# A change to a kernel

A Trainium2 kernel in raw Bass. Each change is traced through the code before it is run; then its result is given, and at the end why.

## The inputs

The reference program's inputs, by name, type and shape:

~~~text
x: float32 [4, 2048, 512]
ctx_1024: float32 [4, 154, 512]
g_xattn: float32 [1]
g_ffn: float32 [1]
L0_xattn_Wq: float32 [512, 512]
L0_xattn_Wk: float32 [512, 512]
L0_xattn_Wv: float32 [512, 512]
L0_xattn_Wo: float32 [512, 512]
L0_ffn_W_r: float32 [512, 512]
L0_ffn_W_k: float32 [512, 512]
L0_ffn_W_v: float32 [512, 512]
L0_ffn_mu_r: float32 [512]
L0_ffn_mu_k: float32 [512]
~~~

## The kernel

This version passes the check below. Parts that the changes do not touch are left out, as marked.

~~~python
from contextlib import ExitStack
import concourse.bass as bass
from concourse import mybir
F32 = mybir.dt.float32
F32R = mybir.dt.float32r
F16 = mybir.dt.float16
ALU = mybir.AluOpType
ACT = mybir.ActivationFunctionType
AX = mybir.AxisListType
HI, LO = 0, 1
PRODUCTS = ((HI, HI), (HI, LO), (LO, HI))
def flamingo_block(nc, x, ctx_columns, g_xattn, g_ffn, Wq, Wk, Wv, Wo, W_r, W_k, W_v, mu_r, mu_k, out):
    B, T, D = x.shape
    H = 16
    DH = D // H
    P = 128
    C = D // P
    G = H // 4
    N = 512
    TT = N // P
    BLOCKS = B * T // N
    PER_BATCH = T // N
    S = 154
# ... lines 24 to 26 left out
    EPS = 1e-5
# ... lines 28 to 34 left out
    with ExitStack() as ctx:
        def sb(name, shape, dt):
            return ctx.enter_context(nc.sbuf_tensor(name, shape, dt))
        def psum(name):
            return ctx.enter_context(nc.psum_tensor(name, [P, 512], F32))
        def sem(name):
            return ctx.enter_context(nc.semaphore(name))
        def as_loaded(name):
            with nc.sbuf_tensor(f"{name}_loaded", [P, 2, C, N], F32) as whole:
                return whole[:, LO, :, :]
        def parts(name):
            return as_loaded(name), sb(name, [P, 2, C, N], F32R)
        (WqT_loaded, WqT), (WoT_loaded, WoT), (WrT_loaded, WrT), (WkT2_loaded, WkT2), (WvT2_loaded, WvT2) = (
            parts(n) for n in ("WqT", "WoT", "WrT", "WkT2", "WvT2"))
# ... lines 49 to 51 left out
        with nc.sbuf_tensor("x2_before", [P, C * N], F32), nc.sbuf_tensor("x2", [P, C, N + 1], F32) as x2:
            pass
        buf2 = sb("buf2", [P, 2, C, N], F32R)
        sb("x2_end", [P, 2 * C], F32)
        buf3_loaded, buf3 = parts("buf3")
        buf4 = sb("buf4", [P, 2, C, N], F32R)
        k_all = sb("k_all", [P, G, S], F32R)
        k_low = sb("k_low", [P, G, P], F32R)
        k_tail = sb("k_tail", [P, 2, G, 4, TAIL], F32R)
        v_main = sb("v_main", [P, 2, D], F16)
        v_tail = sb("v_tail", [P, 2, G, 4, TAIL], F16)
        ones_main = sb("ones_main", [P, DH], F16)
        ones_tail = sb("ones_tail", [P, 4, DH], F16)
        xa = sb("xa", [P, TT, D], F32)
        x1 = sb("x1", [P, TT, D], F32)
        pq = sb("pq", [P, 5, 2, N], F16)
        place = sb("place", [P, 8, N], F32)
        mm = sb("mm", [P, TT, P], F32)
        mT = sb("mT", [P, N], F32R)
        tail_rows = sb("tail_rows", [P, B], F32)
        ident = sb("ident", [P, P], F32)
        negsel = sb("negsel", [P, G, P], F32R)
        mask = sb("mask", [P, 1], F32)
        minus_half = sb("minus_half", [P, 1], F32)
        flag = sb("flag", [P, BLOCKS], F32)
        carry = sb("carry", [P, C], F32)
        mu = sb("mu", [P, 2, C], F32)
# ... lines 79 to 84 stand in the diff
        nm = sb("nm", [P, 2, TT], F32)
        nb = sb("nb", [P, 2, TT], F32)
        eps = sb("eps", [P, 1], F32)
        recip = sb("recip", [P, N // 32], F32)
        k2 = (place[:, 0, :], place[:, 1, :])
        th = (place[:, 4, :], place[:, 2, :])
        kept = place[:, 3, :]
        attn32 = place[:, 5, :]
        diff = place[:, 4:8, :]
        xn2 = (xa[:, 0, :], xa[:, 1, :])
        q32 = (xa[:, 2, :], xa[:, 3, :], xa[:, 2, :], xa[:, 3, :])
        xk_end, xr_end = xnT, buf4
        k2_end = [place[:, c % 2, N // 2 * (c // 2):N // 2 * (c // 2 + 1)] for c in range(C)]
        th_end = [buf3_loaded[:, t, :] for t in range(TT)]
        s_bank = [psum(f"s_bank{n}") for n in range(4)]
        o_bank, d_bank = psum("o_bank"), psum("d_bank")
        g_bank = [psum(f"g_bank{n}") for n in range(2)]
# ... lines 102 to 122 left out
        x1_loaded = [sem(f"x1_loaded{t}") for t in range(TT)]
        out_stored = [sem(f"out_stored{t}") for t in range(TT)]
        bn_ready, mean_ready, var_eps_ready, rstd_ready, norm_ready = (
            [sem(f"{n}{which}") for which in (1, 2)]
            for n in ("bn_ready", "mean_ready", "var_eps_ready", "rstd_ready", "norm_ready"))
        dve_small = sem("dve_small")
        xn1_ready = sem("xn1_ready")
        xn2_ready = sem("xn2_ready")
        xT_done, xT_hi, xT_lo = sem("xT_done"), sem("xT_hi"), sem("xT_lo")
        q_done, q_hi, q_copied, q_lo = sem("q_done"), sem("q_hi"), sem("q_copied"), sem("q_lo")
        max_done = sem("max_done")
        reduced = sem("reduced")
        mT_done, mT_ready = sem("mT_done"), sem("mT_ready")
        scores_done = sem("scores_done")
        p_hi, p_full, p_lo = sem("p_hi"), sem("p_full"), sem("p_lo")
        av_done = sem("av_done")
        d_turned, recip_ready, recip_spread, attn32_ready = (
            sem(n) for n in ("d_turned", "recip_ready", "recip_spread", "attn32_ready"))
        attn_hi, attn_lo = sem("attn_hi"), sem("attn_lo")
        wo_done, x1_ready = sem("wo_done"), sem("x1_ready")
        x2_done, x2_ready = sem("x2_done"), sem("x2_ready")
# ... lines 144 to 149 stand in the diff
        xk_lo, xr_lo = sem("xk_lo"), sem("xr_lo")
        k_done, k2_ready, k2_hi, k2_lo = (sem(n) for n in ("k_done", "k2_ready", "k2_hi", "k2_lo"))
        relu_ready = [sem("relu01_ready"), sem("relu23_ready")]
        out_last = sem("out_last")
        r_done, th_ready, v_done, u_ready, out_ready = (sem(n) for n in ("r_done", "th_ready", "v_done", "u_ready", "out_ready"))
        SCORE_UNITS = G * 5
        score_bank = [s_bank[n % 4] for _ in range(G) for n in range(5)]
        ROUNDS = [[(g, t) for t in range(3)] for g in range(3)] + [[(g, 3) for g in range(3)], [(3, t) for t in range(3)], [(3, 3)]]
        MAX_UNITS = 4 * len(ROUNDS)
        LAST = BLOCKS - 1
        xT_bank = [d_bank, s_bank[1], s_bank[2], s_bank[3]]
        x2_bank = [(o_bank, d_bank)[t % 2] for t in range(TT)]
        mT_bank = o_bank
        xk_bank = [(o_bank, d_bank)[c % 2] for c in range(C)]
        xr_bank = [d_bank, d_bank, o_bank, d_bank]
        K_BANK = R_BANK = V_BANK = WO_BANK = [g_bank[n] for n in (0, 1, 0, 1)]
        HALF = N // 2
        K_END = s_bank[0:2] + s_bank[3:4] + g_bank[0:1]
        R_END = [g_bank[1], d_bank, g_bank[1], d_bank]
        V_END = [s_bank[2], o_bank, s_bank[0], s_bank[1]]
        V3_END = s_bank[2]
        MIX_END = [s_bank[2], o_bank]
        X2_END = [o_bank, d_bank, d_bank, d_bank]
        Q_BANK = [g_bank[n] for n in (1, 0, 1, 0)]
        K_LOADS, V_LOADS, FIRST_TAILS = 7, 5, 5
        early = ((Wk, buf1, buf1_loaded), (Wq, WqT, WqT_loaded), (Wv, buf2, buf2_loaded))
        late = ((Wo, WoT, WoT_loaded), (W_k, WkT2, WkT2_loaded), (W_v, WvT2, WvT2_loaded), (W_r, WrT, WrT_loaded))
        weights = early + late
        gate_of = {len(early): gate[:, 2:3], len(early) + 2: gate[:, 3:4]}
        EARLY_UNITS, ALL_UNITS = C * len(early), C * len(weights)
        def units(n):
            return range(C * n, C * n + C)
        ctx_loaded_at, ctx_parts = (buf3_loaded, xnT_loaded), (buf3, xnT)
        TILES, FIRST_TILE = (2, 3), (0, 2)
        KV = [(0, "k", g) for g in range(G)] + [(0, "v", m) for m in range(2)] + [
            (1, "k", 0), (1, "k", 1), (1, "v", 0), (1, "k", 2), (1, "v", 1), (1, "k", 3), (1, "v", 2)]
        KV_UNITS, FIRST_LATER = len(KV), G + 2
        LATER_STORES = [16 * (B - 1) if kind == "k" else 16 for _, kind, _ in KV[G + 2:]]
        kv_bank = s_bank[0:3] + s_bank[0:1] + [o_bank, d_bank] + [g_bank[n % 2] for n in range(7)]
        k_stage = place[:, 0:3, :].rearrange("p a n -> p (a n)").bitcast(F32R).rearrange("p (h s n) -> p h s n", h=2, s=2)
        first_keys = x1[:, :, :].bitcast(F32R).rearrange("p a n -> p (a n)").rearrange("p (s g n) -> p s g n", s=2, g=G)
        def v_stage(m):
# ... lines 192 to 204 left out
        def half(h):
            return slice(HALF * h, HALF * h + HALF)
        def halves(h):
            return LAST * C + C * h
# ... lines 209 to 214 left out
        def _(sp):
            def load_weight(u, signal):
                sp.dma_start(w_loaded(u), weights[u // C][0][P * (u % C):P * (u % C) + P, :]).then_inc(signal, 16)
            def load_ctx(item):
                first, last = P * FIRST_TILE[item], P * (FIRST_TILE[item] + TILES[item])
                sp.dma_start(ctx_loaded_at[item][:, :, 0:last - first],
                             ctx_columns[:, first:last].rearrange("(c p) n -> p c n", p=P)).then_inc(ctx_loaded[item], 16)
# ... lines 222 to 252 left out
            def load_x1(i, t):
                sp.dma_start(x1[:, t, :], x_tiles[i, t]).then_inc(x1_loaded[t], 16)
# ... lines 255 to 270 left out
            def store_out(i, t):
                sp.wait_ge(out_ready, i * TT + t + 1)
                sp.dma_start(out_tiles[i, t], x1[:, t, :] if t < TT - 1 else kept).then_inc(out_stored[t], 16)
            def keep_x1(i):
                later(sp, out_stored[TT - 1], 16 * i)
                sp.wait_ge(xn2_last, i + 1)
                sp.dma_start(kept, x1[:, TT - 1, :]).then_inc(x1_kept, 16)
# ... lines 278 to 299 left out
            def step(i, ffn, pre):
                if pre:
# ... lines 302 to 328 left out
                if pre:
# ... lines 330 to 334 left out
                if pre:
# ... lines 336 to 340 left out
            with sp.Fori(1, BLOCKS - 1) as i:
                step(i, True, True)
            step(BLOCKS - 1, True, False)
            for t in range(TT - 1):
                store_out(BLOCKS - 1, t)
            sp.wait_ge(out_last, 1)
            sp.dma_start(out_tiles[BLOCKS - 1, TT - 1], kept).then_inc(out_stored[TT - 1], 16)
            for t in range(TT):
                sp.wait_ge(out_stored[t], 16 * BLOCKS)
        @block.gpsimd
        def _(pool):
# ... lines 352 to 368 left out
                                         base=-OVER, pattern=[[-DH, 4], [0, DH]], channel_multiplier=1))
            link(nc.gpsimd.affine_select(out=ones_tail[:, :, :], in_=ones_tail[:, :, :], compare_op=ALU.is_ge, fill=0.0,
                                         base=DH - 1, pattern=[[DH, 4], [0, DH]], channel_multiplier=-1))
            link(nc.gpsimd.memset(tail_rows[:, :], 1.0))
            link(nc.gpsimd.affine_select(out=tail_rows[:, :], in_=tail_rows[:, :], compare_op=ALU.is_ge, fill=0.0,
                                         base=-OVER, pattern=[[-DH, B]], channel_multiplier=1))
            nc.gpsimd.affine_select(out=tail_rows[:, :], in_=tail_rows[:, :], compare_op=ALU.is_ge, fill=0.0,
                                    base=DH - 1, pattern=[[DH, B]], channel_multiplier=-1).then_inc(tails_ready, 1)
            pool.wait_ge(heads_ready, 1)
            link(nc.gpsimd.memset(eps[:, :], EPS))
            pool.wait_ge(ident_ready, 1)
            link(nc.gpsimd.memset(flag[:, 0:BLOCKS:PER_BATCH], 0.0))
            link(nc.gpsimd.memset(carry[:, :], 0.0))
            link(nc.gpsimd.memset(mm[:, :, :], 0.0))
            link(nc.gpsimd.memset(k_tail[:].bitcast(F32), 0.0))
            nc.gpsimd.memset(v_tail[:, :, :, :, :], 0.0).then_inc(consts_ready, 1)
# ... lines 385 to 392 stand in the diff
                    return
                pool.wait_ge(rstd_ready[which], n)
                nc.gpsimd.tensor_tensor(nb[:, which, t:t + 1], nm[:, which, t:t + 1], rstd[:, which, t:t + 1], ALU.mult).then_inc(norm_ready[which], 1)
            def first_column(i):
                later(pool, r_done, i * TT)
                later(pool, carry_ready, i)
                nc.gpsimd.tensor_tensor(x2[:, :, 0], carry[:, :], flag[:, bass.ds(i, 1)].to_broadcast([P, C]), ALU.mult).then_inc(x2_first, 1)
            def difference(i, t):
                pool.wait_ge(x2_ready, i * TT + t + 1)
                if t == 0:
                    pool.wait_ge(x2_first, i + 1)
                    pool.wait_ge(attn_hi, (i + 1) * G)
                tokens, before = slice(1 + P * t, 1 + P * t + P), slice(P * t, P * t + P)
                nc.gpsimd.tensor_tensor(diff[:, :, before], x2[:, :, tokens], x2[:, :, before], ALU.subtract).then_inc(diff_ready, 1)
            def q_low(i, g):
                pool.wait_ge(q_copied, i * G + g + 1)
                nc.gpsimd.tensor_tensor(buf4[:, LO, g, :], q32[g], buf4[:, HI, g, :].bitcast(F32), ALU.subtract).then_inc(q_lo, 1)
            def k2_square(i, c):
                wait_relu(pool, i, c)
                nc.gpsimd.tensor_tensor(k2[c % 2], k2[c % 2], k2[c % 2], ALU.mult).then_inc(k2_ready, 1)
# ... lines 413 to 415 left out
            def attn_low(i, g):
                pool.wait_ge(attn_hi, i * G + g + 1)
                nc.gpsimd.tensor_tensor(buf3[:, LO, g, :], attn32, buf3[:, HI, g, :].bitcast(F32), ALU.subtract).then_inc(attn_lo, 1)
            def output(i, t):
# ... lines 420 to 422 left out
                rows = x1[:, t, :] if t < TT - 1 else kept
                nc.gpsimd.tensor_tensor(rows, th[t % 2], rows, ALU.add).then_inc(out_ready, 1)
# ... lines 425 to 461 left out
            def step(i, ffn, pre):
                if ffn:
                    k2_parts(i - 1)
                if pre:
                    norm(0, i + 1, 0)
                    norm(0, i + 1, 1)
                for g in range(1, G):
# ... lines 469 to 471 left out
                    if pre:
# ... lines 473 to 475 left out
                if pre:
# ... lines 477 to 483 left out
                if not pre:
# ... lines 485 to 497 left out
            with pool.Fori(1, BLOCKS - 1) as i:
                step(i, True, True)
            step(BLOCKS - 1, True, False)
            output(LAST - 1, TT - 1)
            norm(1, LAST, 0)
            norm(1, LAST, 1)
            difference(LAST, 0)
            norm(1, LAST, 2)
            difference(LAST, 2)
            norm(1, LAST, 3)
            difference(LAST, 3)
            for h in range(2):
                for c in range(C):
                    n = halves(h) + c + 1
                    pool.wait_ge(relu_ready[0], 2 * LAST + C * h + c + 1)
                    nc.gpsimd.tensor_tensor(k2_end[c], k2_end[c], k2_end[c], ALU.mult).then_inc(k2_ready, 1)
                    pool.wait_ge(k2_hi, n)
                    nc.gpsimd.tensor_tensor(buf1[:, LO, c, half(h)], k2_end[c], buf1[:, HI, c, half(h)].bitcast(F32),
                                            ALU.subtract).then_inc(k2_lo, 1)
            for t in range(TT - 1):
                pool.wait_ge(u_ready, LAST * TT + t + 2)
                nc.gpsimd.tensor_tensor(x1[:, t, :], th_end[t], x1[:, t, :], ALU.add).then_inc(out_ready, 1)
        @block.scalar
        def _(act):
# ... lines 522 to 563 left out
            def norm2(i, t, pre):
                if t >= 2:
                    act.wait_ge(x2_done, i * TT + t - 1)
                elif pre:
                    act.wait_ge(xT_done, (i + 1) * TT + t + 1)
                act.wait_ge(norm_ready[1], i * (TT - 1) + t + 1)
                nc.scalar.activation(xn2[t % 2], x1[:, t, :], ACT.Identity, bias=nb[:, 1, t:t + 1],
# ... lines 571 to 611 left out
            def attn_high(i, g):
                act.wait_ge(attn32_ready, i * G + g + 1)
                high(buf3[:, HI, g, :], attn32, attn_hi)
# ... lines 615 to 628 left out
            def xk_high(i, c):
                mix_high(i, buf3, c, xk_bank, xk_mixed, xk_hi)
# ... lines 631 to 656 left out
            def step(i, ffn, pre):
# ... lines 658 to 682 left out
                for g in range(1, G):
# ... lines 684 to 688 left out
                    if pre and g == 3:
# ... lines 690 to 699 left out
                    if pre:
                        for t in ((0, 1), (2, 3), ())[g - 1]:
                            norm1(i + 1, t)
                if pre:
# ... lines 704 to 706 left out
                if not pre:
# ... lines 708 to 713 left out
                for t in range(TT):
                    if t < TT - 1:
                        norm2(i, t, pre)
                    x2_copy(i, t)
                if pre:
# ... lines 719 to 722 left out
            with act.Fori(1, BLOCKS - 1) as i:
                step(i, True, True)
            step(BLOCKS - 1, True, False)
            def end_high(dst, h, c, mixed_ready, hi_ready):
                act.wait_ge(mixed_ready, halves(h) + c + 1)
                high(dst[:, HI, c, half(h)], MIX_END[c % 2][:, half(h)], hi_ready)
# ... lines 729 to 732 left out
            def end_relu(h, c):
# ... lines 734 to 736 left out
                nc.scalar.activation(k2_end[c], K_END[c][:, half(h)], ACT.Relu).then_inc(relu_ready[0], 1)
            def end_k2_high(h, c):
                act.wait_ge(k2_ready, halves(h) + c + 1)
                high(buf1[:, HI, c, half(h)], k2_end[c], k2_hi)
            def end_tanh(t):
                act.wait_ge(r_done, LAST * TT + t + 1)
                nc.scalar.activation(th_end[t], R_END[t][:, :], ACT.Tanh, scale=0.5).then_inc(th_ready, 1)
            def end_x2_copy(t):
                act.wait_ge(x2_done, LAST * TT + t + 1)
                later(act, r_done, LAST * TT)
                nc.scalar.activation(x2[:, :, 1 + P * t:1 + P * t + P],
                                     X2_END[t][:, :].rearrange("p (c n) -> p c n", c=C), ACT.Copy).then_inc(x2_ready, 1)
            norm2(LAST, 0, False)
            norm2(LAST, 1, False)
# ... lines 751 to 753 left out
            norm2(LAST, 2, False)
# ... lines 755 to 777 left out
        def _(dve):
# ... lines 779 to 782 left out
            def weight_low(units):
                for u in units:
                    dve.wait_ge(w_hi, u + 1)
                    if u // C in gate_of:
                        nc.vector.scalar_tensor_tensor(w_part(u, LO), w_loaded(u), gate_of[u // C], w_part(u, HI).bitcast(F32),
                                                       ALU.mult, ALU.subtract).then_inc(w_lo, 1)
# ... lines 789 to 795 left out
            def kv_low_part(u):
                dve.wait_ge(kv_hi, u + 1)
                if KV[u] == (0, "v", 0):
                    nc.vector.scalar_tensor_tensor(kv_place(u, LO), kv_product(u), mask[:, :], kv_place(u, HI),
                                                   ALU.mult, ALU.subtract).then_inc(kv_lo, 1)
# ... lines 801 to 804 left out
            def moments(which, i, t, src):
                nc.vector.bn_stats(stats[:, which, t, :], src).then_inc(bn_ready[which], 1)
                dve.wait_ge(bn_ready[which], i * TT + t + 1)
                nc.vector.tensor_scalar(nm[:, which, t:t + 1], stats[:, which, t, 1:2], stats[:, which, t, 4:5], -0.5,
                                        ALU.add, ALU.mult).then_inc(mean_ready[which], 1)
                nc.vector.bn_aggr(mv[:, which, t, :], stats[:, which, t, :]).then_inc(mean_ready[which], 1)
# ... lines 811 to 827 left out
            def xT_low(i, t):
                dve.wait_ge(xT_hi, i * TT + t + 1)
                cols = slice(P * t, P * t + P)
                src = xT_bank[t][:, :].rearrange("p (c n) -> p c n", c=C)
                nc.vector.tensor_tensor(xnT[:, LO, :, cols], src, xnT[:, HI, :, cols].bitcast(F32), ALU.subtract).then_inc(xT_lo, 1)
            def reduce_max(i, r, heads=range(4)):
                (g, t), pairs = ROUNDS[r][0], len(ROUNDS[r])
                for j in heads:
                    if r == j == 0:
                        later(dve, mT_done, i)
                    dve.wait_ge(max_done, i * MAX_UNITS + 4 * r + j + 1)
                    scores = s_bank[j][:, 0:S * pairs].rearrange("p (n s) -> p n s", n=pairs)
                    column = TAIL * j + g
                    maxima = mm[:, t:t + pairs, column] if ROUNDS[r][-1][1] > t else mm[:, t, column:column + pairs]
                    nc.vector.reduce_max(maxima, scores, AX.X).then_inc(reduced, 1)
# ... lines 843 to 845 left out
            def attend(i, g):
# ... lines 847 to 857 left out
                dve.wait_ge(recip_spread, n)
                nc.vector.tensor_tensor(attn32, o_bank[:, :], attn32, ALU.mult).then_inc(attn32_ready, 1)
            def k_relu(i, c, bank=K_BANK):
                dve.wait_ge(k_done, i * C + c + 1)
                dve.wait_ge(k2_lo, i * C + c - 1)
                nc.vector.tensor_scalar(k2[c % 2], bank[c][:, :], 0.0, None, ALU.max).then_inc(relu_ready[1], 1)
            def gated(i, t, bank):
                dve.wait_ge(th_ready, i * TT + t + 1)
                dve.wait_ge(v_done, i * TT + t + 1)
                nc.vector.scalar_tensor_tensor(th[t % 2], th[t % 2], 1.0, bank[:, :], ALU.add, ALU.mult).then_inc(u_ready, 1)
            def residual(i, t, whole=True):
                dve.wait_ge(x1_loaded[t], 16 * (i + 1))
                dve.wait_ge(wo_done, i * TT + t + 1)
                nc.vector.tensor_tensor(x1[:, t, :], WO_BANK[t][:, :], x1[:, t, :], ALU.add).then_inc(x1_ready, 1)
                if whole:
                    moments2(i, t)
# ... lines 874 to 879 stand in the diff
                dve.wait_ge(x2_done, i * TT + t - 1)
                nc.vector.tensor_scalar(xn2[t % 2], x1[:, t, :], mv[:, 1, t, 0:1], rstd[:, 1, t:t + 1],
                                        ALU.subtract, ALU.mult).then_inc(xn2_last, 1)
            def difference_last(i, half):
                if half == 0:
                    dve.wait_ge(diff_ready, (i + 1) * (TT - 1))
                    dve.wait_ge(x2_half, i + 1)
                else:
                    dve.wait_ge(x2_ready, (i + 1) * TT)
                chunks = slice(2 * half, 2 * half + 2)
                nc.vector.tensor_tensor(diff[:, chunks, N - P:N], x2[:, chunks, N - P + 1:N + 1], x2[:, chunks, N - P:N],
                                        ALU.subtract).then_inc(diff_last[half], 1)
            def keep_carry(i):
                dve.wait_ge(x2_ready, (i + 1) * TT)
                dve.wait_ge(x2_first, i + 1)
                nc.vector.tensor_copy(carry[:, :], x2[:, :, N]).then_inc(carry_ready, 1)
            def mix_k(i, c):
# ... lines 897 to 900 left out
                nc.vector.scalar_tensor_tensor(xk_bank[c][:, :], diff[:, c, :], mu[:, 1, c:c + 1], x2[:, c, 0:N], ALU.mult, ALU.add).then_inc(xk_mixed, 1)
            def mix_r(i, c, queries=True):
# ... lines 903 to 908 left out
                nc.vector.scalar_tensor_tensor(xr_bank[c][:, :], diff[:, c, :], mu[:, 0, c:c + 1], x2[:, c, 0:N], ALU.mult, ALU.add).then_inc(xr_mixed, 1)
# ... lines 910 to 914 left out
            def xk_low(i, c):
                mix_low(i, buf3, c, xk_bank, xk_hi, xk_lo)
# ... lines 917 to 920 left out
            nc.vector.tensor_scalar(gate[:, 2:3], gate_tanh[:, 0:1], 1.0, None, ALU.mult).then_inc(dve_small, 1)
            nc.vector.tensor_scalar(gate[:, 3:4], gate_tanh[:, 1:2], 0.5, None, ALU.mult).then_inc(dve_small, 1)
# ... lines 923 to 928 left out
            def step(i, ffn, pre):
# ... lines 930 to 958 left out
                if pre:
                    moments1(i + 1, 0)
                    moments1(i + 1, 1)
                for g in range(1, G):
# ... lines 963 to 969 left out
                    if pre and g == 3:
# ... lines 971 to 980 left out
                    if pre and g == 1:
                        moments1(i + 1, 2)
                        moments1(i + 1, 3)
                if pre:
                    for t in range(1, TT):
                        xT_low(i + 1, t)
                attend(i, G - 1)
                if not pre:
                    return
                reduce_max(i + 1, 0)
                if not ffn:
                    weight_low(units(5)[:2])
                reduce_max(i + 1, 1)
                if not ffn:
                    weight_low(units(5)[2:])
                reduce_max(i + 1, 2)
                residual(i, 0)
                reduce_max(i + 1, 3, (0, 1))
# ... lines 999 to 1005 stand in the diff
                difference_last(i, 1)
                mix_k(i, 1)
                xk_low(i, 0)
                if ffn:
                    gated(i - 1, TT - 1, V_BANK[TT - 1])
                xk_low(i, 1)
                mix_k(i, 2)
                mix_k(i, 3)
                xk_low(i, 2)
                xk_low(i, 3)
                keep_carry(i)
            step(0, False, True)
            with dve.Fori(1, BLOCKS - 1) as i:
                step(i, True, True)
            step(BLOCKS - 1, True, False)
            def end_difference(part):
                dve.wait_ge(x2_ready, LAST * TT + 2)
# ... lines 1023 to 1025 left out
            def end_mix(h, c, m, column, mixed_ready):
                dve.wait_ge(diff_ready, LAST * (TT - 1) + (1, 3)[h])
                dve.wait_ge(diff_last[c // 2], LAST + 1)
# ... lines 1029 to 1032 left out
                nc.vector.scalar_tensor_tensor(MIX_END[c % 2][:, half(h)], diff[:, c, half(h)], mu[:, column, c:c + 1],
                                               x2[:, c, half(h)], ALU.mult, ALU.add).then_inc(mixed_ready, 1)
# ... lines 1035 to 1038 left out
            def end_low(dst, h, c, hi_ready, lo_ready):
                dve.wait_ge(hi_ready, halves(h) + c + 1)
                low(dst[:, LO, c, half(h)], MIX_END[c % 2][:, half(h)], dst[:, HI, c, half(h)], lo_ready)
# ... lines 1042 to 1044 left out
                end_low(xr_end, h, c, xr_hi, xr_lo)
            def end_gated(t):
                dve.wait_ge(th_ready, LAST * TT + t + 1)
                dve.wait_ge(v_done, LAST * TT + t + 1)
                nc.vector.scalar_tensor_tensor(th_end[t], th_end[t], 1.0, V_END[t][:, :], ALU.add, ALU.mult).then_inc(u_ready, 1)
            gated(LAST - 1, TT - 1, V3_END)
            for t in range(3):
                residual(LAST, t)
            end_difference(0)
            end_k_mix(0, 0)
            end_difference(1)
            end_k_mix(0, 1)
            end_k_low(0, 0)
            residual(LAST, 3, False)
            end_k_low(0, 1)
            end_k_mix(0, 2)
# ... lines 1061 to 1067 stand in the diff
            norm2_last(LAST)
            end_r_low(0, 1)
            end_r_mix(0, 2)
            end_r_mix(0, 3)
            end_r_low(0, 2)
            end_r_low(0, 3)
            for mix, rest in ((end_k_mix, end_k_low), (end_r_mix, end_r_low)):
                for c in (0, 2):
                    mix(1, c)
                    mix(1, c + 1)
                    rest(1, c)
                    rest(1, c + 1)
            for t in range(TT):
                end_gated(t)
            dve.wait_ge(x1_kept, 16 * BLOCKS)
            dve.wait_ge(u_ready, BLOCKS * TT + 1)
            nc.vector.tensor_tensor(kept, th_end[TT - 1], kept, ALU.add).then_inc(out_last, 1)
        @block.tensor
        def _(pe):
            def product(dst, stationary, moving, chunks, before=None):
                for c in range(chunks):
                    if before:
                        before(c)
                    for n, (s, m) in enumerate(PRODUCTS):
                        ins = nc.tensor.matmul(dst, stationary(s, c), moving(m, c), start=(c, n) == (0, 0),
                                               stop=(c, n) == (chunks - 1, len(PRODUCTS) - 1))
                return ins
# ... lines 1095 to 1098 left out
            def cols(n):
                return slice(P * n, P * n + P)
            def rows(j):
                return slice(DH * j, DH * j + DH)
            def keys_or_values(u, before=None):
                item, kind, n = KV[u]
                if u == 0:
                    pe.wait_ge(ctx_lo, TILES[0])
                elif u == 3:
                    pe.wait_ge(kv_lo, 1)
                elif u == G:
                    pe.wait_ge(w_lo_pool, C)
                elif u == FIRST_LATER:
                    pe.wait_ge(ctx_lo_pool, TILES[1])
                    pe.wait_ge(q_copied, G)
                elif u > FIRST_LATER + 1:
                    pe.wait_ge(kv_lo, u - 1)
                if kind == "k":
                    product(kv_product(u), lambda s, c: buf1[:, s, c, cols(n)], lambda m, c: ctx_parts[item][:, m, c, 0:P * TILES[item]], C,
                            (lambda c: pe.wait_ge(w_lo, c + 1)) if u == 0 else None).then_inc(kv_done, 1)
                else:
                    product(kv_product(u), lambda s, c: ctx_parts[item][:, s, c, cols(n)], lambda m, c: buf2[:, m, c, :], C,
                            before).then_inc(kv_done, 1)
            for u in range(G):
                keys_or_values(u)
            def xT(i, t, loop):
                pe.wait_ge(xn1_ready, i * TT + t + 1)
                if loop and t == 0:
                    pe.wait_ge(attn32_ready, i * G - 1)
                elif loop:
                    pe.wait_ge(p_lo, i * SCORE_UNITS - 4 + t)
                transposed(xT_bank[t], [xa[:, t, cols(c)] for c in range(C)]).then_inc(xT_done, 1)
            def maxima(i, r):
                if r == 0:
                    pe.wait_ge(k_loaded, 16 * K_LOADS * (i + 1) - 16 * FIRST_TAILS)
                    if isinstance(i, int) and i == 0:
                        pe.wait_ge(first_tails, FIRST_TAILS)
                    later(pe, p_lo, i * SCORE_UNITS)
                    pe.wait_ge(xT_lo, (i + 1) * TT)
                else:
                    pe.wait_ge(reduced, i * MAX_UNITS + 4 * r)
                pe.wait_ge(q_hi, i * G + ROUNDS[r][-1][0] + 1)
                for n, (g, t) in enumerate(ROUNDS[r]):
                    for j in range(4):
                        ins = nc.tensor.matmul(s_bank[j][:, S * n:S * n + S], buf4[rows(j), HI, g, cols(t)], k_all[rows(j), g, :],
                                               start=True, stop=True)
                        if n == len(ROUNDS[r]) - 1:
                            ins.then_inc(max_done, 1)
            def query(i, g, loop, before=None):
                if not loop:
                    later(pe, q_copied, g - 1)
                product(Q_BANK[g][:, :], lambda s, c: WqT[:, s, c, cols(g)], lambda m, c: xnT[:, m, c, :], C,
                        before).then_inc(q_done, 1)
            def maxima_transposed(i):
                pe.wait_ge(reduced, (i + 1) * MAX_UNITS)
                later(pe, x2_ready, i * TT - 1)
                transposed(mT_bank, [mm[:, t, :] for t in range(TT)]).then_inc(mT_done, 1)
            def head_scores(i, g):
                if g:
                    pe.wait_ge(p_lo, i * SCORE_UNITS + 5 * g)
                pe.wait_ge(q_lo, i * G + g + 1)
                for k, (s, q) in enumerate(PRODUCTS):
                    for j in range(4):
                        keys = k_all[rows(j), g, 0:P] if s == HI else k_low[rows(j), g, :]
                        nc.tensor.matmul(s_bank[j][:, :], keys, buf4[rows(j), q, g, :], start=k == 0, stop=False)
                if g == 0:
                    pe.wait_ge(mT_ready, i + 1)
                for j in range(4):
                    nc.tensor.matmul(s_bank[j][:, :], negsel[rows(j), g, DH * j:DH * j + 1].to_broadcast([DH, P]), mT[rows(j), :],
                                     start=False, stop=True).then_inc(scores_done, 1)
            def tail_scores(i, g):
                pe.wait_ge(p_lo, i * SCORE_UNITS + 5 * g + 1)
                for k, (s, q) in enumerate(PRODUCTS):
                    nc.tensor.matmul(s_bank[0][:, :], k_tail[:, s, g, :, :].rearrange("p j s -> p (j s)"), buf4[:, q, g, :],
                                     start=k == 0, stop=False)
                nc.tensor.matmul(s_bank[0][:, :], negsel[:, g, :], mT[:, :], start=False, stop=True).then_inc(scores_done, 1)
            def values(i, g, pre):
# ... lines 1176 to 1180 left out
                elif g == G - 1 and pre:
# ... lines 1182 to 1190 left out
                        for j in range(4):
                            one = ones_main[:, :] if n == 0 else ones_tail[:, j, :]
                            ins = nc.tensor.matmul(d_bank[rows(j), :], one, pq[:, 4 if n else j, q, :],
                                                   start=(n, q) == (0, HI), stop=(n, q) == (1, LO))
                ins.then_inc(av_done, 1)
            def project(i, t, pre, before=None):
                def whole(c):
                    if before:
                        before(c)
                    if t == 0:
                        pe.wait_ge(attn_lo, i * G + c + 1)
                if t >= 2:
                    pe.wait_ge(x1_ready, i * TT + t - 1)
                elif pre:
                    pe.wait_ge(q_copied, (i + 1) * G + t + 2)
                elif t == 0:
# ... lines 1207 to 1213 stand in the diff
                else:
                    pe.wait_ge(xn2_last, i + 1)
                if t < 2:
                    pe.wait_ge(attn32_ready, (i + 1) * G)
                else:
                    pe.wait_ge(x2_ready, i * TT + t - 1)
                transposed(x2_bank[t], [xn2[t % 2][:, cols(c)] for c in range(C)]).then_inc(x2_done, 1)
            def ffn_k(i, columns, before=None):
                if columns == (0, 1):
                    pe.wait_ge(q_copied, (i + 1) * G + 4)
                else:
                    wait_relu(pe, i, columns[0] - 2)
                for e in range(C):
                    if before:
                        before(e)
                    pe.wait_ge(xk_lo, i * C + e + 1)
                    for c in columns:
                        if e == 0 and c == 1:
                            pe.wait_ge(u_ready, i * TT + 1)
                        for n, (s, m) in enumerate(PRODUCTS):
                            ins = nc.tensor.matmul(K_BANK[c][:, :], WkT2[:, s, e, cols(c)], buf3[:, m, e, :],
# ... lines 1235 to 1237 left out
            def ffn_r(i, t):
# ... lines 1239 to 1242 left out
                product(R_BANK[t][:, :], lambda s, c: buf2[:, s, c, cols(t)], lambda m, c: WrT[:, m, c, :], C,
                        (lambda c: pe.wait_ge(xr_lo, i * C + c + 1)) if t == 0 else None).then_inc(r_done, 1)
            def ffn_v(i, t, beside=None):
                if t == TT - 1:
                    pe.wait_ge(x1_ready, (i + 2) * TT)
# ... lines 1248 to 1250 left out
            def v_product(i, t, bank, before=None):
                if t == 0:
                    pe.wait_ge(k2_lo, (i + 1) * C)
                product(bank[:, :], lambda s, c: buf1[:, s, c, cols(t)], lambda m, c: WvT2[:, m, c, :], C, before).then_inc(v_done, 1)
            def at(chunk, what):
                return lambda c: what() if c == chunk else None
            for t in range(TT):
                if t in (1, 2):
                    pe.wait_ge(kv_lo, t + 1)
                xT(0, t, False)
            pe.wait_ge(w_lo, 2 * C)
            pe.wait_ge(xT_hi, TT)
            for n, (s, m) in enumerate(((HI, HI), (LO, HI), (HI, LO))):
                if m == LO:
                    pe.wait_ge(xT_lo, TT)
                for c in range(C):
                    ins = nc.tensor.matmul(Q_BANK[0][:, :], WqT[:, s, c, cols(0)], xnT[:, m, c, :], start=(n, c) == (0, 0),
                                           stop=(n, c) == (len(PRODUCTS) - 1, C - 1))
            ins.then_inc(q_done, 1)
            query(0, 1, False, at(1, lambda: maxima(0, 0)))
            query(0, 2, False, at(1, lambda: maxima(0, 1)))
            query(0, 3, False, at(1, lambda: maxima(0, 2)))
            maxima(0, 3)
            keys_or_values(G, at(3, lambda: maxima(0, 4)))
            def step(i, ffn, pre):
                if ffn:
                    ffn_k(i - 1, (0, 1))
                    maxima(i, 5)
                    ffn_k(i - 1, (2,), before=at(2, lambda: maxima_transposed(i)))
                else:
                    keys_or_values(G + 1, at(3, lambda: maxima(i, 5)))
                    maxima_transposed(i)
                head_scores(i, 0)
                if ffn:
                    ffn_k(i - 1, (3,))
                else:
                    keys_or_values(FIRST_LATER)
                tail_scores(i, 0)
                if ffn:
                    ffn_r(i - 1, 0)
                else:
                    keys_or_values(FIRST_LATER + 1)
                values(i, 0, pre)
# ... lines 1294 to 1296 left out
                else:
                    keys_or_values(FIRST_LATER + 2)
# ... lines 1299 to 1301 left out
                else:
                    keys_or_values(FIRST_LATER + 3)
                values(i, 1, pre)
# ... lines 1305 to 1307 left out
                else:
                    keys_or_values(FIRST_LATER + 4)
# ... lines 1310 to 1312 left out
                else:
                    keys_or_values(FIRST_LATER + 5)
                values(i, 2, pre)
# ... lines 1316 to 1318 left out
                else:
                    keys_or_values(KV_UNITS - 1)
                if pre:
# ... lines 1322 to 1325 left out
                if pre:
                    for t in range(1, TT):
                        xT(i + 1, t, True)
                values(i, 3, pre)
# ... lines 1330 to 1333 left out
                if pre:
# ... lines 1335 to 1340 left out
                    query(i + 1, 1, True, at(2, lambda: maxima(i + 1, 0)))
                    pe.wait_ge(q_copied, (i + 1) * G + 1)
                    query(i + 1, 2, True, at(3, lambda: maxima(i + 1, 1)))
                    project(i, 0, pre, at(3, lambda: maxima(i + 1, 2)))
                    project(i, 1, pre)
                    project(i, 2, pre, at(0, lambda: maxima(i + 1, 3)))
                    x2_transposed(i, 0)
                    project(i, 3, pre)
                    x2_transposed(i, 1)
                    pe.wait_ge(x1_ready, i * TT + 3)
                    query(i + 1, 3, True, at(3, lambda: x2_transposed(i, 2)))
# ... lines 1352 to 1356 left out
                    maxima(i + 1, 4)
            step(0, False, True)
            with pe.Fori(1, BLOCKS - 1) as i:
                step(i, True, True)
            step(BLOCKS - 1, True, False)
            def end_x2_transposed(t):
                if t < TT - 1:
                    pe.wait_ge(xn2_ready, LAST * (TT - 1) + t + 1)
                else:
                    pe.wait_ge(xn2_last, LAST + 1)
                if t < 2:
                    pe.wait_ge(attn32_ready, BLOCKS * G)
                else:
                    pe.wait_ge(x2_ready, LAST * TT + t)
                transposed(X2_END[t], [xn2[t % 2][:, cols(c)] for c in range(C)]).then_inc(x2_done, 1)
            def end_k(h, before):
                if h == 0:
                    pe.wait_ge(x1_ready, LAST * TT + 3)
                else:
                    pe.wait_ge(relu_ready[0], 2 * LAST + C)
                for e in range(C):
                    before(e)
                    pe.wait_ge(xk_lo, halves(h) + e + 1)
                    for c in range(C):
                        for n, (s, m) in enumerate(PRODUCTS):
                            ins = nc.tensor.matmul(K_END[c][:, half(h)], WkT2[:, s, e, cols(c)], xk_end[:, m, e, half(h)],
# ... lines 1383 to 1385 left out
            def end_r(t):
                if t == 0:
                    pe.wait_ge(x1_ready, BLOCKS * TT)
                elif t == 1:
                    pe.wait_ge(x2_ready, BLOCKS * TT)
                else:
                    pe.wait_ge(th_ready, LAST * TT + t - 1)
                product(R_END[t][:, :], lambda s, c: xr_end[:, s, c, cols(t)], lambda m, c: WrT[:, m, c, :], C,
                        lambda c: pe.wait_ge(xr_lo, halves(t // 2) + c + 1)).then_inc(r_done, 1)
            def end_v(t):
                if t < 2:
                    pe.wait_ge(xr_lo, halves(1) + C)
                else:
                    pe.wait_ge(relu_ready[0], 2 * LAST + C + t - 1)
                product(V_END[t][:, :], lambda s, c: buf1[:, s, c, cols(t)], lambda m, c: WvT2[:, m, c, :], C,
                        lambda c: pe.wait_ge(k2_lo, halves(t // 2) + c + 1)).then_inc(v_done, 1)
            product(V3_END[:, :], lambda s, c: buf1[:, s, c, cols(TT - 1)], lambda m, c: WvT2[:, m, c, :], C).then_inc(v_done, 1)
            for t in range(2):
                project(LAST, t, False)
            project(LAST, 2, False, at(2, lambda: end_x2_transposed(0)))
            project(LAST, 3, False, at(2, lambda: end_x2_transposed(1)))
            end_k(0, at(1, lambda: end_x2_transposed(2)))
# ... lines 1408 to 1435 left out
~~~

## The check

Each version is built for the chip and then run in the instruction-level simulator with its race detector on. The run must end, and the outputs must be finite and agree with the reference within bounds. A version can fail by a data race, a semaphore race, a deadlock, NaN or inf, wrong values, a read of memory that it has not written, or a refusal by the build. The simulator fills memory that was never written with NaN and refuses most reads of bytes that still belong to an earlier tile.

## Change 1, to the kernel above

~~~diff
--- before.py
+++ after.py
@@ -79,6 +79,7 @@
         gate = sb("gate", [P, 4], F32)
         gate_tanh = sb("gate_tanh", [P, 2], F32)
         stats = sb("stats", [P, 2, TT, 6], F32)
+        stats_last = sb("stats_last", [P, 2, 6], F32)
         mv = sb("mv", [P, 2, TT, 2], F32)
         ve = sb("ve", [P, 2, TT], F32)
         rstd = sb("rstd", [P, 2, TT], F32)
@@ -144,6 +145,7 @@
         x2_first, carry_ready = sem("x2_first"), sem("carry_ready")
         diff_ready = sem("diff_ready")
         xn2_last, x2_half = sem("xn2_last"), sem("x2_half")
+        wo_half, x1_half, bn_half, aggregated = (sem(n) for n in ("wo_half", "x1_half", "bn_half", "aggregated"))
         diff_last = [sem("diff_last01"), sem("diff_last23")]
         xk_mixed, xk_hi = sem("xk_mixed"), sem("xk_hi")
         xr_mixed, xr_hi = sem("xr_mixed"), sem("xr_hi")
@@ -385,8 +387,9 @@
             def norm(which, i, t):
                 n = i * TT + t + 1
                 last = which == 1 and t == TT - 1
-                pool.wait_ge(mean_ready[which], 2 * n)
-                nc.gpsimd.tensor_tensor(ve[:, which, t:t + 1], mv[:, which, t, 1:2], eps[:, :], ALU.add).then_inc(var_eps_ready[which], 1)
+                if not last:
+                    pool.wait_ge(mean_ready[which], 2 * n)
+                    nc.gpsimd.tensor_tensor(ve[:, which, t:t + 1], mv[:, which, t, 1:2], eps[:, :], ALU.add).then_inc(var_eps_ready[which], 1)
                 pool.wait_ge(var_eps_ready[which], n)
                 nc.gpsimd.tensor_tensor(rstd[:, which, t:t + 1], ve[:, which, t:t + 1], minus_half[:, :], ALU.pow).then_inc(rstd_ready[which], 1)
                 if last:
@@ -874,6 +877,28 @@
             def moments2(i, t):
                 dve.wait_ge(x1_ready, i * TT + t + 1)
                 moments(1, i, t, x1[:, t, :])
+            def aggregate_last(i, values):
+                nc.vector.bn_aggr(mv[:, 1, TT - 1, :], values).then_inc(aggregated, 1)
+                dve.wait_ge(aggregated, i + 1)
+                nc.vector.tensor_scalar(ve[:, 1, TT - 1:TT], mv[:, 1, TT - 1, 1:2], EPS, None, ALU.add).then_inc(var_eps_ready[1], 1)
+            def residual_last(i):
+                t = TT - 1
+                dve.wait_ge(x1_loaded[t], 16 * (i + 1))
+                for h in range(2):
+                    if h == 0:
+                        dve.wait_ge(wo_half, i + 1)
+                    else:
+                        dve.wait_ge(wo_done, i * TT + t + 1)
+                    nc.vector.tensor_tensor(x1[:, t, half(h)], WO_BANK[t][:, half(h)], x1[:, t, half(h)],
+                                            ALU.add).then_inc((x1_half, x1_ready)[h], 1)
+                    if h == 0:
+                        dve.wait_ge(x1_half, i + 1)
+                    else:
+                        dve.wait_ge(x1_ready, i * TT + t + 1)
+                    nc.vector.bn_stats(stats_last[:, h, :], x1[:, t, half(h)]).then_inc((bn_half, bn_ready[1])[h], 1)
+                dve.wait_ge(bn_half, i + 1)
+                dve.wait_ge(bn_ready[1], i * TT + t + 1)
+                aggregate_last(i, stats_last[:, :, :])
             def norm2_last(i):
                 t = TT - 1
                 dve.wait_ge(rstd_ready[1], i * TT + t + 1)
@@ -999,7 +1024,7 @@
                 residual(i, 1)
                 reduce_max(i + 1, 3, (2, 3))
                 residual(i, 2)
-                residual(i, 3)
+                residual_last(i)
                 norm2_last(i)
                 difference_last(i, 0)
                 mix_k(i, 0)
@@ -1061,7 +1086,10 @@
             end_k_mix(0, 3)
             end_k_low(0, 2)
             end_k_low(0, 3)
-            moments2(LAST, 3)
+            dve.wait_ge(x1_ready, BLOCKS * TT)
+            nc.vector.bn_stats(stats[:, 1, TT - 1, :], x1[:, TT - 1, :]).then_inc(bn_ready[1], 1)
+            dve.wait_ge(bn_ready[1], BLOCKS * TT)
+            aggregate_last(LAST, stats[:, 1, TT - 1, :])
             end_r_mix(0, 0)
             end_r_mix(0, 1)
             end_r_low(0, 0)
@@ -1207,7 +1235,12 @@
                     pe.wait_ge(u_ready, i * TT)
                 else:
                     pe.wait_ge(th_ready, i * TT)
-                product(WO_BANK[t][:, :], lambda s, c: buf3[:, s, c, cols(t)], lambda m, c: WoT[:, m, c, :], C, whole).then_inc(wo_done, 1)
+                if t < TT - 1 or not pre:
+                    product(WO_BANK[t][:, :], lambda s, c: buf3[:, s, c, cols(t)], lambda m, c: WoT[:, m, c, :], C, whole).then_inc(wo_done, 1)
+                else:
+                    for h in range(2):
+                        product(WO_BANK[t][:, half(h)], lambda s, c: buf3[:, s, c, cols(t)], lambda m, c: WoT[:, m, c, half(h)],
+                                C).then_inc((wo_half, wo_done)[h], 1)
             def x2_transposed(i, t):
                 if t < TT - 1:
                     pe.wait_ge(xn2_ready, i * (TT - 1) + t + 1)
~~~

### Trace

1. Hunks in order.
- Hunk 1: new SBUF tensor `stats_last` [P, 2, 6] F32, 48 bytes per partition.
- Hunk 2: new semaphores `wo_half`, `x1_half`, `bn_half`, `aggregated`.
- Hunk 3: Pool `norm` skips the `mean_ready` wait and the `ve` add when `which == 1` and `t == 3`, and keeps the wait on `var_eps_ready`.
- Hunk 4: DVE gains `aggregate_last` and `residual_last`, touching `mv`, `ve`, `x1`, `WO_BANK[3]`, `stats_last`, `bn_ready[1]`, `x1_ready`, `var_eps_ready[1]`.
- Hunk 5: the step calls `residual_last(i)` in place of `residual(i, 3)`.
- Hunk 6: the end replaces `moments2(LAST, 3)` with an explicit `bn_stats` and `aggregate_last`.
- Hunk 7: PE `project(i, 3, pre)` with `pre` makes two 256-column products into `WO_BANK[3]`.

2. Space and operands. The new tensor itself is 48 bytes per partition, and the full total cannot be formed from the printed lines. `half(h)` gives 0:256 and 256:512, and it is defined before the engine blocks. D is C * 128, and the passing code pairs `x1[:, t, :]` with a 512-column bank, so D = 512 and C = 4. The residual halves match at [128, 256]. `stats_last[:, h, :]` receives both six-value groups before `aggregate_last` reads them. The waits on `bn_half` and `bn_ready[1]` order those reads. The scalar `EPS` is the same value that `eps` holds. Uninitialised reads are not the problem here.

3. Do the two products disturb each other's sums? Group 0 ends before group 1 begins, because PE matmuls complete in program order. Group 1's first matmul has `start=True`. The Trainium skill's page on PSUM says this clears the written bits of the whole 2 KiB bank on the quadrants written, but not the data. Half 0 receives no later accumulation, so its values remain.

4. Who reads half 0, and when? `WO_BANK` is `g_bank` at (0, 1, 0, 1), so tile 3 uses `g_bank[1]`. With i = 0, PE finishes `product(WO_BANK[t][:, half(0)], ...)`, increments `wo_half` to 1, and goes straight on to 12 matmuls into columns 256:512 of `g_bank[1]`. There is no wait between the trips of `for h in range(2)`, and `before` and `whole` are not passed. DVE passes `dve.wait_ge(wo_half, i + 1)` at 1 and reads `WO_BANK[t][:, half(0)]` in the `tensor_tensor`.

5. Can some other wait put that DVE read after the PE writes? Before it DVE has passed `wo_done` at 3 in `residual(0, 2)` and `x1_loaded[3]`. Neither comes from half 1. The half-1 completion is `wo_done` = 4, and DVE waits on it only after the half-0 add. The reverse order would need a PE wait that covers the half-0 add, such as one on `x1_half`; only DVE waits on that, and PE has no wait between the two products. The two accesses cover all 128 partitions of one bank, and no edge orders them. The byte ranges are disjoint, but the page on PSUM says a TensorE write and a VectorE read of one bank and quadrant collide even at disjoint columns. Each product has 12 matmuls, so the window is wide, and DVE is often already waiting for `wo_half`. The retained tail shows the contrasting pattern: `end_k(1, ...)` waits for `relu_ready[0]` at `2 * LAST + C`, all four reads of the first halves, before it writes the second halves of those banks. This is a PSUM bank conflict in block 0.

6. Next, the count on `var_eps_ready[1]`. In block 0, Pool increments it for tiles 0, 1 and 2, and DVE for tile 3. `norm(1, 0, 2)` waits for 3. Does DVE's increment have to come after Pool's third? `residual_last` waits on `x1_loaded`, `wo_half`, `wo_done`, `x1_half`, `x1_ready`, `bn_half` and `bn_ready[1]`. On the printed lines, PE's third projection waits for `x1_ready` and earlier queue work, including `x2_transposed(i, 0)`, which needs only tile 0's norm. Pool's tile-2 add may therefore be late. DVE's increment may then be the third and release Pool's `pow` while its own `ve` write is in flight. That is a possible semaphore race, later in block 0 than step 5's access.

7. The count on `mean_ready[1]`. `moments` increments it twice per tile. `residual_last` and `aggregate_last` never do, so a block now supplies 6 instead of 8. The remaining wait is `pool.wait_ge(mean_ready[which], 2 * n)` with n = i * 4 + t + 1.
- Block 0: waits 2, 4, 6 against 2, 4, 6. All are met.
- Block 1: waits 10, 12, 14. The count starts at 6 and reaches 8, 10, 12 after tiles 0, 1, 2.
`norm(1, 1, 0)` passes late, after tile 1, and `norm(1, 1, 1)` after tile 2. `norm(1, 1, 2)` needs 14 and the block ends at 12.

8. Could DVE supply the missing two later? After `residual_last(1)` it enters `norm2_last(1)` and waits for `rstd_ready[1]` at 8. Pool must first pass `norm(1, 1, 2)`. The end code, which prints norm 2 ahead of norm 3, shows Pool's order; the loop's own lines are left out. Even with another order, tile 2 has no further supply before DVE continues. The engines block each other in block 1, so a middle or last trip is not reached.

9. Remaining places. `x1_ready` still gains one per tile, since half 0 increments `x1_half`. `bn_ready[1]` gains one per tile too. In block 0 `aggregated` rises to 1 against `i + 1`. `bn_aggr` of two 256-element groups describes the same 512 values. In the end code, the wait `BLOCKS * TT` is the full tile count of both `x1_ready` and `bn_ready[1]`. These counts agree.

10. Weighing. Three faults stand: the unordered PE write and DVE read of `g_bank[1]` in block 0, the possible mix of increments on `var_eps_ready[1]` slightly later in block 0, and the certain stall in block 1 on `mean_ready[1]`. The bank conflict has no ordering edge on any schedule and is met first, so a race detector should report it before the stall. The forecast is a data race of the PSUM bank kind. The deadlock is the main alternative if the detector does not report that conflict.

Verdict before the run: it fails with a data race (chance of passing: 2 in 100).

### Result

The version failed with a data race.

~~~text
PsumBankConflict: PSUM bank conflict (core 0): DVE READ(g_bank1) and the earlier PE WRITE(g_bank1) both use PSUM bank 7, partitions 0-31, and nothing orders them: the earlier instruction is PE instruction #692 and engine DVE is only synchronized with PE instructions through #680.
Prior Instruction I-3441 :  PE Matmult out=[dt.float32@g_bank1_set+256:[[512, 128], [1, 256]]] in=[dt.float32r@WoT_set+1792:[[4096, 128], [1, 256]], dt.float32r@buf3_set+3968:[[4096, 128], [1, 128]]] start_tensor_calc=False stop_tensor_calc=True tile_size=(128, 128) tile_position=(0, 0)  update:S[wo_done]++1
Current Instruction I-1945 : DVE TensorTensor wait:S[wo_half]>=1 out=[dt.float32@x1_set+1536:[[2048, 128], [1, 256]]] in=[dt.float32@g_bank1_set:[[512, 128], [1, 256]], dt.float32@x1_set+1536:[[2048, 128], [1, 256]]] op=AluOpType.add  update:S[x1_half]++1
~~~

## Trying a fix

Steps 4 and 5: DVE I-1945 reads `g_bank1` after `wo_half`, PE is ordered only through #680, and #692 writes half 1. Another bank, `d_bank`, keeps the overlap, with its release awaited. Steps 6 to 8 also need ordered `var_eps_ready[1]` increments and six `mean_ready[1]` per block.

~~~diff
--- before.py
+++ after.py
@@ -389,5 +389,5 @@
                 last = which == 1 and t == TT - 1
                 if not last:
-                    pool.wait_ge(mean_ready[which], 2 * n)
+                    pool.wait_ge(mean_ready[which], 2 * (i * (TT - which) + t + 1))
                     nc.gpsimd.tensor_tensor(ve[:, which, t:t + 1], mv[:, which, t, 1:2], eps[:, :], ALU.add).then_inc(var_eps_ready[which], 1)
                 pool.wait_ge(var_eps_ready[which], n)
@@ -881,4 +881,5 @@
                 nc.vector.bn_aggr(mv[:, 1, TT - 1, :], values).then_inc(aggregated, 1)
                 dve.wait_ge(aggregated, i + 1)
+                dve.wait_ge(var_eps_ready[1], i * TT + TT - 1)
                 nc.vector.tensor_scalar(ve[:, 1, TT - 1:TT], mv[:, 1, TT - 1, 1:2], EPS, None, ALU.add).then_inc(var_eps_ready[1], 1)
             def residual_last(i):
@@ -890,5 +891,5 @@
                     else:
                         dve.wait_ge(wo_done, i * TT + t + 1)
-                    nc.vector.tensor_tensor(x1[:, t, half(h)], WO_BANK[t][:, half(h)], x1[:, t, half(h)],
+                    nc.vector.tensor_tensor(x1[:, t, half(h)], (d_bank, WO_BANK[t])[h][:, half(h)], x1[:, t, half(h)],
                                             ALU.add).then_inc((x1_half, x1_ready)[h], 1)
                     if h == 0:
@@ -1240,5 +1241,5 @@
                 else:
                     for h in range(2):
-                        product(WO_BANK[t][:, half(h)], lambda s, c: buf3[:, s, c, cols(t)], lambda m, c: WoT[:, m, c, half(h)],
+                        product((d_bank, WO_BANK[t])[h][:, half(h)], lambda s, c: buf3[:, s, c, cols(t)], lambda m, c: WoT[:, m, c, half(h)],
                                 C).then_inc((wo_half, wo_done)[h], 1)
             def x2_transposed(i, t):
@@ -1380,4 +1381,5 @@
                     x2_transposed(i, 0)
                     project(i, 3, pre)
+                    pe.wait_ge(x1_half, i + 1)
                     x2_transposed(i, 1)
                     pe.wait_ge(x1_ready, i * TT + 3)
~~~

Half 0 now uses `d_bank`, free after `attn32_ready` in `x2_transposed(i, 0)`, and PE waits for `x1_half` before the next transpose there. The tile-3 increment follows Pool's third, and Pool's waits become 2, 4, 6, then 8, 10, 12. DVE produces `x1_half` before its new wait, so no cycle shows. Left-out uses of `d_bank`, left-out readers of the counts and the two-group `bn_aggr` are the remaining risks. No space is added. Chance of passing: 84 in 100.

The patched version passed the check.

The patched version passed, but was not run on a chip. It cures the bank fault and keeps half 0's add beside half 1's matmuls. It gives up some freedom: PE waits for `x1_half` before `x2_transposed(i, 1)`, and DVE waits for Pool's third `ve` add. The `mean_ready[1]` and `var_eps_ready[1]` edits were not tested alone, so no run shows the need for either; for `mean_ready[1]` the count in step 7 shows it from the printed lines. The forecast names its left-out uses as risks.

## Why change 1 failed

The rule is that TensorE and VectorE must not be in one PSUM bank and quadrant at the same time, even at disjoint columns. It comes from the Trainium skill's page on PSUM. The unsplit kernel was protected by a single `wo_done` after the whole bank was written.

A chip would be harmed (not run). That page reports that such an overlap in time raises `PSUM_COLLISION`, and that the reader mostly gets wrong data.

The trace in hindsight. The forecast was right; steps 4 and 5 decided it. Step 6 is false in "PE's third projection waits for `x1_ready` and earlier queue work, including `x2_transposed(i, 0)`": that call follows `project(i, 2)` and precedes only `project(i, 3)`. No run tested its `var_eps_ready[1]` doubt alone; the patched version adds the missing order. Step 7 recounts correctly: 6 increments a block, with block 1 waiting for 10, 12, 14 and reaching 12. No run reached that stall, and the patched version changes the waits to 8, 10, 12. Step 8 touched Pool's left-out loop order, but its argument does not need it.

To carry over. When one PSUM result is split so that a reader starts on the first part, check that the matmuls of the next part go to another bank or another quadrant, or that a wait orders them and that read, whichever comes first; disjoint columns do not separate them.
